# A change to a kernel

A Trainium2 kernel in Tile. Each change is traced through the code before it is run; then its result is given, and at the end why.

## The kernel

This version passes the check below.

~~~python
from contextlib import ExitStack
import concourse.bass as bass
import concourse.tile as tile
from concourse import mybir
from concourse.bass import ts
from concourse.masks import make_causal_mask, make_identity
from concourse._compat import with_exitstack
F32 = mybir.dt.float32
F32R = mybir.dt.float32r
U8 = mybir.dt.uint8
AF = mybir.ActivationFunctionType
ALU = mybir.AluOpType
AX = mybir.AxisListType
ROTARY_BASE = 10000.0
INFTY_APPROX = 1e30
LN_EPS = 1e-5
@with_exitstack
def kernel_body(
    ctx: ExitStack,
    tc: tile.TileContext,
    x: bass.AP,
    wq: bass.AP,
    wk: bass.AP,
    wv: bass.AP,
    wo: bass.AP,
    k0: bass.AP,
    k1: bass.AP,
    k2: bass.AP,
    s0: bass.AP,
    s1: bass.AP,
    s2: bass.AP,
    cos_t: bass.AP,
    sin_t: bass.AP,
    out: bass.AP,
):
    nc = tc.nc
    P = 128
    B, T, M = x.shape
    H, D = wq.shape[1], wq.shape[2]
    HD = H * D
    F0, F1 = k0.shape[1], k1.shape[1]
    NT = T // P
    NM = M // P
    NF0, NF1 = F0 // P, F1 // P
    VH = 512 // D
    HALF = D // 2
    N_SLOTS = B * H
    wpool = ctx.enter_context(tc.tile_pool(name="weights", bufs=1))
    cpool = ctx.enter_context(tc.tile_pool(name="consts", bufs=1))
    xpool = ctx.enter_context(tc.tile_pool(name="x", bufs=2))
    npool = ctx.enter_context(tc.tile_pool(name="xn", bufs=1))
    hpool = ctx.enter_context(tc.tile_pool(name="ffn", bufs=1))
    work = ctx.enter_context(tc.tile_pool(name="work", bufs=2))
    small = ctx.enter_context(tc.tile_pool(name="small", bufs=8))
    ps_mm = ctx.enter_context(tc.tile_pool(name="ps_mm", bufs=2, space=bass.MemoryType.PSUM))
    ps_s = ctx.enter_context(tc.tile_pool(name="ps_s", bufs=2, space=bass.MemoryType.PSUM))
    ps_t = ctx.enter_context(tc.tile_pool(name="ps_t", bufs=2, space=bass.MemoryType.PSUM))
    ps_y = ctx.enter_context(tc.tile_pool(name="ps_y", bufs=1, space=bass.MemoryType.PSUM))
    def load_x(b):
        t = xpool.tile([P, NT, M], F32, tag="x", name=f"x_{b}")
        nc.sync.dma_start(t, x[b].rearrange("(c p) m -> p c m", p=P))
        return t
    xs = {0: xpool.tile([P, NT, M], F32, tag="x", name="x_0")}
    for c in range(NT):
        (nc.scalar if c % 2 else nc.sync).dma_start(xs[0][:, c, :], x[0, ts(c, P), :])
    wv_sb = wpool.tile([P, NM, HD], F32, tag="wv", name="wv_sb")
    wq_sb = wpool.tile([P, NM, HD], F32, tag="wq", name="wq_sb")
    wk_sb = wpool.tile([P, NM, HD], F32, tag="wk", name="wk_sb")
    def load_w(engine, sb, w, h0, h1):
        engine.dma_start(
            sb[:, :, h0 * D : h1 * D],
            w[:, h0:h1, :].rearrange("(c p) h d -> p c (h d)", p=P),
        )
    cos_sb = cpool.tile([P, T], F32, tag="cos", name="cos_sb")
    sin_sb = cpool.tile([P, T], F32, tag="sin", name="sin_sb")
    s_sb = cpool.tile([P, 3], F32, tag="s", name="s_sb")
    k0_sb = [
        hpool.tile([P, 2, F0], U8, tag="h1h", name=f"k0_{c}", bufs=2) for c in range(NM)
    ]
    k1_sb = work.tile([P, NF0, F1], U8, tag="v", name="k1_sb")
    k2_sb = hpool.tile([P, NF1, M], U8, tag="h1l", name="k2_sb", bufs=2)
    wo_sb = wpool.tile([P, H, M], F32, tag="wo", name="wo_sb")
    load_w(nc.sync, wq_sb, wq, 0, 2)
    load_w(nc.scalar, wk_sb, wk, 0, 2)
    nc.sync.dma_start(cos_sb, cos_t)
    nc.scalar.dma_start(sin_sb, sin_t)
    for i, s in enumerate((s0, s1, s2)):
        nc.scalar.dma_start(s_sb[:, i : i + 1], s.partition_broadcast(P))
    load_w(nc.sync, wv_sb, wv, 0, VH)
    for c in range(NM):
        nc.sync.dma_start(k0_sb[c], k0.rearrange("(i c p) f -> c p i f", p=P, c=NM)[c])
    load_w(nc.sync, wq_sb, wq, 2, H)
    load_w(nc.sync, wk_sb, wk, 2, H)
    nc.sync.dma_start(k1_sb, k1.rearrange("(c p) f -> p c f", p=P))
    load_w(nc.sync, wv_sb, wv, VH, H)
    nc.sync.dma_start(wo_sb, wo.rearrange("h d m -> d h m"))
    nc.sync.dma_start(k2_sb, k2.rearrange("(c p) f -> p c f", p=P))
    ident = cpool.tile([P, P], F32, tag="ident", name="ident")
    make_identity(nc, ident)
    causal = cpool.tile([P, P], F32, tag="causal", name="causal")
    make_causal_mask(nc, causal, mask_val=-INFTY_APPROX)
    half_sb = cpool.tile([P, NT], F32, tag="half", name="half_sb")
    nc.gpsimd.memset(half_sb, -0.5)
    w0_sb = wpool.tile([P, NM, F0], F32R, tag="w0", name="w0_sb")
    w1_sb = wpool.tile([P, NF0, F1], F32R, tag="w1", name="w1_sb")
    w2_sb = wpool.tile([P, NF1, M], F32R, tag="w2", name="w2_sb")
    sg_sb = cpool.tile([P, 3], F32, tag="sg", name="sg_sb")
    sg2_sb = cpool.tile([P, 3], F32, tag="sg2", name="sg2_sb")
    nsg_sb = cpool.tile([P, 3], F32, tag="nsg", name="nsg_sb")
    ab_sb = cpool.tile([P, 3], F32, tag="ab", name="ab_sb")
    c_sb = cpool.tile([P, 1], F32, tag="c", name="c_sb")
    def make_scales():
        neg = small.tile([P, 3], F32, tag="neg", name="neg", bufs=1)
        nc.vector.tensor_scalar(neg, s_sb, 0.0, None, ALU.is_lt)
        nc.vector.tensor_scalar(sg_sb, s_sb, 0.0, None, ALU.is_gt)
        nc.vector.tensor_tensor(sg_sb, sg_sb, neg, ALU.subtract)
        nc.vector.tensor_scalar(sg2_sb, sg_sb, 2.0, None, ALU.mult)
        nc.vector.tensor_scalar(nsg_sb, sg_sb, -1.0, None, ALU.mult)
        nc.vector.tensor_tensor(ab_sb, s_sb, sg_sb, ALU.mult)
        nc.vector.tensor_scalar(c_sb, ab_sb[:, 0:1], ab_sb[:, 1:2], 8.0, ALU.mult, ALU.mult)
        nc.vector.tensor_tensor(c_sb, c_sb, ab_sb[:, 2:3], ALU.mult)
    def make_w0():
        for c in range(NM):
            kb = hpool.tile([P, F0], F32, tag="h0h", name=f"kb_{c}")
            nc.vector.tensor_scalar(kb, k0_sb[c][:, 1, :], sg_sb[:, 0:1], None, ALU.mult)
            nc.vector.scalar_tensor_tensor(
                w0_sb[:, c, :], k0_sb[c][:, 0, :], sg_sb[:, 0:1], kb, ALU.mult, ALU.subtract
            )
    def make_w1(reduced, raised):
        for c in range(NF0):
            if c % 2:
                behind(nc.scalar.activation(
                    w1_sb[:, c, :], k1_sb[:, c, :], AF.Identity,
                    bias=nsg_sb[:, 1:2], scale=sg2_sb[:, 1:2],
                ), raised)
            else:
                behind(nc.vector.tensor_scalar(
                    w1_sb[:, c, :], k1_sb[:, c, :], sg2_sb[:, 1:2], sg_sb[:, 1:2],
                    ALU.mult, ALU.subtract,
                ), reduced)
    def make_w2(reduced):
        behind(nc.vector.tensor_scalar(
            w2_sb, k2_sb, sg2_sb[:, 2:3], sg_sb[:, 2:3], ALU.mult, ALU.subtract
        ), reduced)
    def behind(instruction, after):
        if after is not None:
            tc.add_manual_dep(instruction.ins, after.ins.name, mybir.DependencyInfo(
                mybir.DependencyClass.NoSync, mybir.DependencyReason.DATA
            ), reason="in its slot")
    xns, xnTs, halves = {}, {}, {}
    def layernorm(b, after=None):
        xt = xs[b]
        st = small.tile([P, NT, nc.vector.BN_STATS_DIM], F32, tag="st", name=f"st_{b}", bufs=2)
        mv = small.tile([P, NT, nc.vector.BN_AGGR_DIM], F32, tag="mv", name=f"mv_{b}", bufs=2)
        for c in range(NT):
            begun = nc.vector.bn_stats(st[:, c, :], xt[:, c, :])
            behind(begun, after)
            nc.vector.bn_aggr(mv[:, c, :], st[:, c, :])
        rs = small.tile([P, NT], F32, tag="rs", name=f"rs_{b}", bufs=2)
        nc.gpsimd.tensor_scalar(rs, mv[:, :, 1], LN_EPS, None, ALU.add)
        raised = nc.gpsimd.tensor_tensor(rs, rs, half_sb, ALU.pow)
        xn = npool.tile([P, NT, M], F32, tag="xn", name=f"xn_{b}")
        for c in range(NT):
            nc.vector.tensor_scalar(
                xn[:, c, :], xt[:, c, :], mv[:, c, 0:1], rs[:, c : c + 1],
                ALU.subtract, ALU.mult,
            )
        xns[b] = xn
        return raised
    def transpose_xn(b):
        xn = xns.pop(b)
        xnT = npool.tile([P, NM, T], F32, tag="xnT", name=f"xnT_{b}")
        xh = npool.tile([P, NM, T], F32R, tag="xh", name=f"xh_{b}")
        xl = npool.tile([P, NM, T], F32R, tag="xl", name=f"xl_{b}")
        xnTs[b], halves[b] = xnT, (xh, xl)
        ready = []
        for m in range(NM):
            pt = ps_t.tile([P, T], F32, tag="t", name=f"pxn_{b}_{m}")
            for c in range(NT):
                nc.tensor.transpose(pt[:, ts(c, P)], xn[:, c, ts(m, P)], ident)
            nc.vector.tensor_copy(xnT[:, m, :], pt)
            if b == 0 and m == NM - 1:
                make_scales()
            ready.append(pt)
            if b or m:
                for n, pt in enumerate(ready, m + 1 - len(ready)):
                    nc.scalar.activation(xh[:, n, :], pt, AF.Identity, scale=c_sb)
                    nc.vector.scalar_tensor_tensor(
                        xl[:, n, :], xnT[:, n, :], c_sb, xh[:, n, :].bitcast(F32),
                        ALU.mult, ALU.subtract,
                    )
                ready.clear()
            yield
    vts, qks, probs, oTs = {}, {}, {}, {}
    def project_v(b, g):
        xnT = xnTs[b]
        vt = work.tile([P, NT, VH * D], F32, tag="v", name=f"v_{b}_{g}")
        vts[b, g] = vt
        for c in range(NT):
            pv = ps_mm.tile([P, T], F32, tag="mm", name=f"pv_{b}_{g}_{c}")
            for m in range(NM):
                nc.tensor.matmul(
                    pv, xnT[:, m, ts(c, P)], wv_sb[:, m, ts(g, VH * D)],
                    start=(m == 0), stop=(m == NM - 1),
                )
            nc.scalar.copy(vt[:, c, :], pv)
            yield
    def project_qk(g):
        b, h = divmod(g, H)
        res = []
        for name, w in (("q", wq_sb), ("k", wk_sb)):
            pq = ps_mm.tile([P, T], F32, tag="mm", name=f"p{name}_{b}_{h}")
            for m in range(NM):
                nc.tensor.matmul(
                    pq, w[:, m, ts(h, D)], xnTs[b][:, m, :],
                    start=(m == 0), stop=(m == NM - 1),
                )
            sw = work.tile([P, T], F32, tag="sw", name=f"sw{name}_{b}_{h}")
            nc.scalar.copy(sw[0:HALF, :], pq[HALF:D, :])
            nc.scalar.copy(sw[HALF:D, :], pq[0:HALF, :])
            rt = work.tile([P, T], F32, tag=f"{name}T", name=f"{name}T_{b}_{h}")
            nc.vector.tensor_tensor(rt, pq, cos_sb, ALU.mult)
            nc.gpsimd.tensor_tensor(sw, sw, sin_sb, ALU.mult)
            nc.gpsimd.tensor_tensor(rt, rt, sw, ALU.add)
            res.append(rt)
        qks[g] = res
    def score_row(g, ic):
        qT, kT = qks[g]
        n = (ic + 1) * P
        ps = ps_s.tile([P, T], F32, tag="s", name=f"s_{g}_{ic}")
        nc.tensor.matmul(ps[:, :n], qT[:, ts(ic, P)], kT[:, :n], start=True, stop=True)
        nc.vector.tensor_tensor(ps[:, ts(ic, P)], ps[:, ts(ic, P)], causal, ALU.add)
        nmax = small.tile([P, 1], F32, tag="nmax", name=f"nmax_{g}_{ic}")
        reduced = nc.vector.tensor_reduce(nmax, ps[:, :n], AX.X, ALU.max, negate=True)
        p = work.tile([P, n], F32, tag=f"p{ic}", name=f"p_{g}_{ic}")
        l = small.tile([P, 1], F32, tag="l", name=f"l_{g}_{ic}")
        raised = nc.scalar.activation(p, ps[:, :n], AF.Exp, bias=nmax, accum_out=l)
        rl = small.tile([P, 1], F32, tag="rl", name=f"rl_{g}_{ic}")
        nc.vector.reciprocal(rl, l)
        nc.gpsimd.tensor_scalar(p, p, rl, 1.0, ALU.mult, ALU.mult)
        probs.setdefault(g, []).append(p)
        return reduced, raised
    def transpose_p(g, jc, pts):
        n = (NT - jc) * P
        pt = ps_t.tile([P, T], F32, tag="t", name=f"pp_{g}_{jc}")
        for ic in range(jc, NT):
            nc.tensor.transpose(pt[:, ts(ic - jc, P)], probs[g][ic][:, ts(jc, P)], ident)
        pT = work.tile([P, n], F32, tag=f"pT{jc}", name=f"pT_{g}_{jc}")
        if jc % 2 == 0:
            nc.vector.tensor_copy(pT, pt[:, :n])
        else:
            nc.scalar.copy(pT, pt[:, :n])
        pts.append(pT)
    def attend(g, pts):
        b, h = divmod(g, H)
        vt = vts[b, h // VH]
        po = ps_t.tile([P, T], F32, tag="t", name=f"po_{g}")
        for jc in range(NT):
            nc.tensor.matmul(
                po[:, jc * P :], vt[:, jc, ts(h % VH, D)], pts[jc],
                start=(jc == 0), stop=(jc == NT - 1),
            )
        oT = work.tile([P, T], F32, tag="oT", name=f"oT_{g}")
        nc.vector.tensor_copy(oT, po)
        oTs[g] = oT
        del probs[g]
    ys, y_done = {}, {}
    N_Y = H + 2 * NF1
    def add_y(b, lhsT, rhs):
        if b not in ys:
            ys[b] = [
                ps_y.tile([P, 2, M], F32, tag=f"y{i}", name=f"y{i}_{b}")
                for i in range(NT // 2)
            ]
            y_done[b] = [0] * NT
        for c in range(NT):
            nc.tensor.matmul(
                ys[b][c // 2][:, c % 2, :], lhsT[:, ts(c, P)], rhs,
                start=(y_done[b][c] == 0 and c % 2 == 0), stop=(y_done[b][c] == N_Y - 1),
                skip_group_check=True,
            )
            y_done[b][c] += 1
            yield
    def project_o(g):
        b, h = divmod(g, H)
        for _ in add_y(b, oTs.pop(g), wo_sb[:, h, :]):
            pass
    def store(b):
        assert y_done[b] == [N_Y] * NT
        xt = xs.pop(b)
        for i in range(NT // 2):
            rows = xt[:, 2 * i : 2 * i + 2, :]
            nc.vector.tensor_tensor(rows, rows, ys[b][i], ALU.add)
            nc.sync.dma_start(
                out[b, 2 * i * P : 2 * (i + 1) * P, :].rearrange("(c p) m -> p c m", p=P),
                rows,
            )
    h0s, h1s = {}, {}
    def ffn0(b, f):
        if f == 0:
            h0s[b] = [
                hpool.tile([P, NF0, T], F32R, tag=f"h0{n}", name=f"h0{n}_{b}") for n in "hl"
            ]
        ph = ps_mm.tile([P, T], F32, tag="mm", name=f"ph0_{b}_{f}")
        for c in range(NM):
            for i in range(2):
                nc.tensor.matmul(
                    ph, w0_sb[:, c, ts(f, P)], halves[b][i][:, c, :],
                    start=(c == 0 and i == 0), stop=(c == NM - 1 and i == 1),
                )
                if c < NM - 1 or i == 0:
                    yield
        hi, lo = h0s[b][0][:, f, :], h0s[b][1][:, f, :]
        nc.scalar.activation(hi, ph, AF.Relu)
        nc.vector.scalar_tensor_tensor(lo, ph, 0.0, hi.bitcast(F32), ALU.max, ALU.subtract)
        yield
    def ffn1(b, f):
        ph = ps_mm.tile([P, T], F32, tag="mm", name=f"ph1_{b}_{f}")
        for c in range(NF0):
            for i in range(2):
                nc.tensor.matmul(
                    ph, w1_sb[:, c, ts(f, P)], h0s[b][i][:, c, :],
                    start=(c == 0 and i == 0), stop=(c == NF0 - 1 and i == 1),
                )
                if c < NF0 - 1 or i == 0:
                    yield
        hi = hpool.tile([P, T], F32R, tag="h1h", name=f"h1h_{b}_{f}", bufs=2)
        lo = hpool.tile([P, T], F32R, tag="h1l", name=f"h1l_{b}_{f}", bufs=2)
        nc.scalar.activation(hi, ph, AF.Relu)
        nc.vector.scalar_tensor_tensor(lo, ph, 0.0, hi.bitcast(F32), ALU.max, ALU.subtract)
        h1s[b, f] = (hi, lo)
        yield
    def ffn2(b, f):
        for r in h1s.pop((b, f)):
            yield from add_y(b, r, w2_sb[:, f, :])
    def some(gen, n):
        for _ in range(n):
            if next(gen, gen) is gen:
                return
    def rest(*gens):
        for gen in gens:
            for _ in gen:
                pass
    def scale_wq(engine, h0, h1, after):
        for c in range(NM):
            cols = wq_sb[:, c, h0 * D : h1 * D]
            if engine is nc.scalar:
                behind(engine.mul(cols, cols, 1.0 / D), after)
            else:
                behind(engine.tensor_scalar(cols, cols, 1.0 / D, None, ALU.mult), after)
    def turn(g, part, pts):
        if 0 <= g < N_SLOTS:
            transpose_p(g, 2 * part, pts)
            transpose_p(g, 2 * part + 1, pts)
    def first_slot():
        l0 = [ffn0(0, f) for f in range(NF0)]
        project_qk(1)
        pv = project_v(0, 0)
        next(pv)
        next(pv)
        for ic in range(NT):
            reduced, raised = score_row(0, ic)
            rest(l0[ic])
            next(pv, None)
        scale_wq(nc.scalar, 2, H, raised)
        rest(*l0[NT:])
        make_w1(reduced, raised)
    def slot_of_head_0(g):
        b = g // H
        pts = []
        if b < B:
            l0 = [ffn0(b, f) for f in range(NF0)]
            project_qk(g + 1)
        else:
            l0 = [iter(())] * NF0
        last = ffn2(b - 1, NF1 - 1)
        for ic in range(NT):
            if b < B:
                score_row(g, ic)
            if ic == 0:
                rest(ffn2(b - 1, NF1 - 2))
            elif ic == 1:
                rest(ffn1(b - 1, NF1 - 1))
            else:
                rest(l0[ic - 2])
        turn(g - 1, 0, pts)
        rest(l0[2])
        project_o(g - 2)
        rest(l0[3])
        turn(g - 1, 1, pts)
        rest(l0[4])
        attend(g - 1, pts)
        rest(l0[5])
        some(last, NT)
        rest(l0[6], last, l0[7])
    def slot_of_head_1(g):
        b = g // H
        pts = []
        if b < B:
            project_qk(g + 1)
            xs_next(b + 1)
            tile = ffn1(b, 0)
        else:
            tile = iter(())
        for ic, n in enumerate((0, 4, 3, 3)):
            if b < B:
                reduced, _ = score_row(g, ic)
            if ic == 0 and g > 1:
                project_o(g - 2)
            some(tile, n)
        if g == 1:
            make_w2(reduced)
        turn(g - 1, 0, pts)
        some(tile, 4)
        turn(g - 1, 1, pts)
        rest(tile)
        if g - 1 < N_SLOTS:
            attend(g - 1, pts)
        if b:
            store(b - 1)
    def slot(g):
        b, h = divmod(g, H)
        pts = []
        if g + 1 < N_SLOTS:
            project_qk(g + 1)
        tile = ffn1(b, h - 1)
        turned = transpose_xn(b + 1) if h == H - 2 and b + 1 < B else iter(())
        for ic in range(NT):
            reduced, _ = score_row(g, ic)
            if ic == 0:
                rest(ffn2(b, h - 2))
            else:
                some(tile, 4)
            if ic % 2 == 0:
                next(turned, None)
        turn(g - 1, 0, pts)
        project_o(g - 2)
        turn(g - 1, 1, pts)
        rest(tile)
        attend(g - 1, pts)
        if h == 2:
            for gv in range(1, HD // (VH * D)):
                rest(project_v(b, gv))
        if b + 1 < B:
            if h == H - 4:
                layernorm(b + 1, reduced)
            if h == H - 1:
                rest(project_v(b + 1, 0))
    def xs_next(b):
        if b < B:
            xs[b] = load_x(b)
    with tc.manual_schedule(engines={mybir.EngineType.PE}):
        with tc.manual_schedule(engines={mybir.EngineType.DVE}):
            scale_wq(nc.gpsimd, 0, 2, layernorm(0))
            rest(transpose_xn(0))
            project_qk(0)
            make_w0()
        first_slot()
        for g in range(1, N_SLOTS + 2):
            (slot_of_head_0, slot_of_head_1, slot)[min(g % H, 2)](g)
_INS = [
    "L0_attn_x", "L0_attn_wq", "L0_attn_wk", "L0_attn_wv", "L0_attn_wo",
    "L0_ffn_k0", "L0_ffn_k1", "L0_ffn_k2", "L0_ffn_s0", "L0_ffn_s1", "L0_ffn_s2",
]
_OUTS = [((16, 512, 256), "float32")]
def _rope_tables(length, width):
    import numpy as np
    half = width // 2
    freqs = np.power(
        np.float32(ROTARY_BASE), -np.arange(half, dtype=np.float32) / np.float32(half)
    ).astype(np.float32)
    radians = freqs[:, None] * np.arange(length, dtype=np.float32)[None, :]
    cos, sin = np.cos(radians), np.sin(radians)
    return (
        np.concatenate([cos, cos]).astype(np.float32),
        np.concatenate([-sin, sin]).astype(np.float32),
    )
def kernel(**inputs):
    import numpy as _np
    import concourse.bacc as _bacc
    import concourse.tile as _tile
    from concourse import mybir as _mybir
    from concourse.bass_utils import run_bass_kernel_spmd as _run
    nc = _bacc.Bacc("TRN2", target_bir_lowering=False, num_devices=1)
    arrays, args = {}, []
    def give(name, a):
        arrays[name] = a
        args.append(nc.dram_tensor(name, a.shape, _mybir.dt.from_np(a.dtype), kind="ExternalInput").ap())
    for name in _INS:
        give(f"in_{name}_dram", _np.ascontiguousarray(inputs[name]))
    length = inputs["L0_attn_x"].shape[1]
    width = inputs["L0_attn_wq"].shape[2]
    for name, a in zip(("cos", "sin"), _rope_tables(length, width)):
        give(f"{name}_dram", a)
    for i, (shape, dtype) in enumerate(_OUTS):
        dt = _mybir.dt.from_np(_np.dtype(dtype))
        args.append(nc.dram_tensor(f"out_{i}_dram", shape, dt, kind="ExternalOutput").ap())
    with _tile.TileContext(nc) as tc:
        kernel_body(tc, *args)
    r = _run(nc, [arrays], core_ids=[0])
    got = tuple(r.results[0][f"out_{i}_dram"] for i in range(len(_OUTS)))
    return got[0]
~~~

## The check

Each version is built for the chip and then run in the instruction-level simulator with its race detector on. The run must end, and the outputs must be finite and agree with the reference within bounds. A version can fail by a data race, a semaphore race, a deadlock, NaN or inf, wrong values, a read of memory that it has not written, or a refusal by the build. The simulator fills memory that was never written with NaN and refuses most reads of bytes that still belong to an earlier tile. Tile gives a tile its slot at its first write; tiles of one tag take their slots in the order in which the code first writes them, while other ready work may be reordered; a deadlock over slots is found when the kernel is built. The race detector takes semaphore waits and drains, with what follows from them, as order. Queue order serves between TensorE's matmuls and transposes, except in the row-tile case below; on another engine it does not order a compute instruction's write after an earlier compute instruction's read, whatever the distance. It also counts as data races, when nothing orders them, two engines on one PSUM bank and 32-partition quadrant, reads included; two matmuls from different row tiles of one tiling mode into one bank and quadrant; and two Pool instructions in which different Q7 cores both read or both write the same 16 partitions, the cores being counted from each operand's start partition. A wait on an engine's compute instruction covers its earlier compute instructions. Most reads of SBUF or PSUM bytes last written under another tensor's name are refused, padding included.

## Change 1, to the kernel above

~~~diff
--- before.py
+++ after.py
@@ -52,9 +52,9 @@
     hpool = ctx.enter_context(tc.tile_pool(name="ffn", bufs=1))
     work = ctx.enter_context(tc.tile_pool(name="work", bufs=2))
     small = ctx.enter_context(tc.tile_pool(name="small", bufs=8))
-    ps_mm = ctx.enter_context(tc.tile_pool(name="ps_mm", bufs=2, space=bass.MemoryType.PSUM))
+    ps_mm = ctx.enter_context(tc.tile_pool(name="ps_mm", bufs=3, space=bass.MemoryType.PSUM))
     ps_s = ctx.enter_context(tc.tile_pool(name="ps_s", bufs=2, space=bass.MemoryType.PSUM))
-    ps_t = ctx.enter_context(tc.tile_pool(name="ps_t", bufs=2, space=bass.MemoryType.PSUM))
+    ps_t = ctx.enter_context(tc.tile_pool(name="ps_t", bufs=1, space=bass.MemoryType.PSUM))
     ps_y = ctx.enter_context(tc.tile_pool(name="ps_y", bufs=1, space=bass.MemoryType.PSUM))
     def load_x(b):
         t = xpool.tile([P, NT, M], F32, tag="x", name=f"x_{b}")
@@ -191,7 +191,12 @@
                     )
                 ready.clear()
             yield
-    vts, qks, probs, oTs = {}, {}, {}, {}
+    Q = 32
+    NQ = P // Q
+    NB = NT * (NT + 1) // 2
+    vts, qks, zts, pTs, oTs = {}, {}, {}, {}, {}
+    def block(ic, jc):
+        return ic * (ic + 1) // 2 + jc
     def project_v(b, g):
         xnT = xnTs[b]
         vt = work.tile([P, NT, VH * D], F32, tag="v", name=f"v_{b}_{g}")
@@ -232,38 +237,41 @@
         nc.vector.tensor_tensor(ps[:, ts(ic, P)], ps[:, ts(ic, P)], causal, ALU.add)
         nmax = small.tile([P, 1], F32, tag="nmax", name=f"nmax_{g}_{ic}")
         reduced = nc.vector.tensor_reduce(nmax, ps[:, :n], AX.X, ALU.max, negate=True)
-        p = work.tile([P, n], F32, tag=f"p{ic}", name=f"p_{g}_{ic}")
+        p = work.tile([P, n], F32, tag=f"p{ic}", name=f"p_{g}_{ic}", bufs=1)
         l = small.tile([P, 1], F32, tag="l", name=f"l_{g}_{ic}")
         raised = nc.scalar.activation(p, ps[:, :n], AF.Exp, bias=nmax, accum_out=l)
         rl = small.tile([P, 1], F32, tag="rl", name=f"rl_{g}_{ic}")
         nc.vector.reciprocal(rl, l)
         nc.gpsimd.tensor_scalar(p, p, rl, 1.0, ALU.mult, ALU.mult)
-        probs.setdefault(g, []).append(p)
+        if ic == 0:
+            zts[g] = work.tile([P, NQ, NB, Q], F32, tag="z", name=f"z_{g}")
+        nc.vector.transpose(
+            zts[g][:, :, block(ic, 0) : block(ic + 1, 0), :].rearrange("p j c a -> p c j a"),
+            p.rearrange("p (c j a) -> p c j a", j=NQ, a=Q),
+        )
         return reduced, raised
-    def transpose_p(g, jc, pts):
-        n = (NT - jc) * P
-        pt = ps_t.tile([P, T], F32, tag="t", name=f"pp_{g}_{jc}")
-        for ic in range(jc, NT):
-            nc.tensor.transpose(pt[:, ts(ic - jc, P)], probs[g][ic][:, ts(jc, P)], ident)
-        pT = work.tile([P, n], F32, tag=f"pT{jc}", name=f"pT_{g}_{jc}")
-        if jc % 2 == 0:
-            nc.vector.tensor_copy(pT, pt[:, :n])
-        else:
-            nc.scalar.copy(pT, pt[:, :n])
-        pts.append(pT)
-    def attend(g, pts):
+    def spread(g):
+        zs = zts.pop(g)
+        pT = work.tile([P, NQ, NB, Q], F32, tag="pT", name=f"pT_{g}")
+        for i in range(NQ):
+            for j in range(NQ):
+                nc.sync.dma_start(pT[ts(j, Q), i, :, :], zs[ts(i, Q), j, :, :])
+        pTs[g] = pT
+    def attend(g):
+        if not 0 <= g < N_SLOTS:
+            return
         b, h = divmod(g, H)
-        vt = vts[b, h // VH]
+        vt, pT = vts[b, h // VH], pTs.pop(g)
         po = ps_t.tile([P, T], F32, tag="t", name=f"po_{g}")
         for jc in range(NT):
-            nc.tensor.matmul(
-                po[:, jc * P :], vt[:, jc, ts(h % VH, D)], pts[jc],
-                start=(jc == 0), stop=(jc == NT - 1),
-            )
+            for ic in range(jc, NT):
+                nc.tensor.matmul(
+                    po[:, ts(ic, P)], vt[:, jc, ts(h % VH, D)], pT[:, :, block(ic, jc), :],
+                    start=(jc == 0 and ic == 0), stop=(jc == ic), skip_group_check=True,
+                )
         oT = work.tile([P, T], F32, tag="oT", name=f"oT_{g}")
         nc.vector.tensor_copy(oT, po)
         oTs[g] = oT
-        del probs[g]
     ys, y_done = {}, {}
     N_Y = H + 2 * NF1
     def add_y(b, lhsT, rhs):
@@ -348,10 +356,6 @@
                 behind(engine.mul(cols, cols, 1.0 / D), after)
             else:
                 behind(engine.tensor_scalar(cols, cols, 1.0 / D, None, ALU.mult), after)
-    def turn(g, part, pts):
-        if 0 <= g < N_SLOTS:
-            transpose_p(g, 2 * part, pts)
-            transpose_p(g, 2 * part + 1, pts)
     def first_slot():
         l0 = [ffn0(0, f) for f in range(NF0)]
         project_qk(1)
@@ -362,12 +366,12 @@
             reduced, raised = score_row(0, ic)
             rest(l0[ic])
             next(pv, None)
+        spread(0)
         scale_wq(nc.scalar, 2, H, raised)
         rest(*l0[NT:])
         make_w1(reduced, raised)
     def slot_of_head_0(g):
         b = g // H
-        pts = []
         if b < B:
             l0 = [ffn0(b, f) for f in range(NF0)]
             project_qk(g + 1)
@@ -383,19 +387,16 @@
                 rest(ffn1(b - 1, NF1 - 1))
             else:
                 rest(l0[ic - 2])
-        turn(g - 1, 0, pts)
-        rest(l0[2])
+        if b < B:
+            spread(g)
         project_o(g - 2)
-        rest(l0[3])
-        turn(g - 1, 1, pts)
-        rest(l0[4])
-        attend(g - 1, pts)
-        rest(l0[5])
+        rest(l0[2], l0[3])
+        attend(g - 1)
+        rest(l0[4], l0[5])
         some(last, NT)
         rest(l0[6], last, l0[7])
     def slot_of_head_1(g):
         b = g // H
-        pts = []
         if b < B:
             project_qk(g + 1)
             xs_next(b + 1)
@@ -410,17 +411,14 @@
             some(tile, n)
         if g == 1:
             make_w2(reduced)
-        turn(g - 1, 0, pts)
-        some(tile, 4)
-        turn(g - 1, 1, pts)
+        if b < B:
+            spread(g)
         rest(tile)
-        if g - 1 < N_SLOTS:
-            attend(g - 1, pts)
+        attend(g - 1)
         if b:
             store(b - 1)
     def slot(g):
         b, h = divmod(g, H)
-        pts = []
         if g + 1 < N_SLOTS:
             project_qk(g + 1)
         tile = ffn1(b, h - 1)
@@ -433,11 +431,10 @@
                 some(tile, 4)
             if ic % 2 == 0:
                 next(turned, None)
-        turn(g - 1, 0, pts)
+        spread(g)
         project_o(g - 2)
-        turn(g - 1, 1, pts)
         rest(tile)
-        attend(g - 1, pts)
+        attend(g - 1)
         if h == 2:
             for gv in range(1, HD // (VH * D)):
                 rest(project_v(b, gv))
~~~

### Trace

1. Hunks in order.
 - Pools: `ps_mm` goes from 2 to 3 bufs, and `ps_t` from 2 to 1.
 - New `Q`, `NQ`, `NB`, `zts`, `pTs` and `block`.
 - `score_row`: tags `p{ic}` get bufs=1, a new tag `z` [P,4,10,32] appears, and a VectorE transpose is added.
 - `transpose_p` is replaced by `spread`, which issues 16 sync DMAs into tag `pT`.
 - `attend` becomes ten block matmuls into `po` (tag `t`).
 - `turn` is removed, and `spread(g)` is placed in every slot.

2. Sizes. The output gives B=16, T=512, M=256, so NT=4 and NM=2. `l0[7]` gives NF0=8. `ffn1(b, h - 1)` together with `NF1 - 1` gives NF1=H. The partition use of heads gives D=128, so VH=4. `h == H - 4` must be reached in `slot` (h at least 2), which with groups of 4 heads gives H=8.

3. PSUM banks. `ps_mm` has 3, `ps_s` 2, `ps_t` 1, and `ps_y` has tags y0 and y1 of 2 KiB each, so 2. The sum is 8 of 8, which fits exactly.

4. SBUF bytes per partition, small tiles padded to 32:
 - weights: 3·8192 + 8192 (wo) + 8192 (w0) + 32768 (w1) + 8192 (w2) = 81920
 - consts: 5120 + 7·32 = 5344
 - x: 8192
 - xn: 16384
 - ffn: 32768 + 8192 = 40960
 - work: v 16384, sw 4096, qT 4096, kT 4096, p 5120, z 10240, pT 10240, oT 4096 = 58368
 - small: 768 + 32 + 192 + 64 + 64 = 1120

 It fits by about 500 bytes, as long as nothing unseen takes more.

5. Is the blockwise transpose right? VectorE transposes 32×32 blocks, so z[32i+r, j, blk, s] = p[32i+s, 128·jc + 32j + r]. The DMA `pT[ts(j, Q), i, :, :]` from `zs[ts(i, Q), j, :, :]` gives pT[32j+r, i, blk, s] the same value: key 32j+r, query 32i+s. `pT[:, :, block(ic, jc), :]` reads 4×32 queries in order. Blocks run 0 for ic=0, 1..2, 3..5 and 6..9, so all ten are written before `spread`. The values agree. Each DMA keeps its partition in dim 0 and has 32 partitions. The Trainium skill's VectorE page gives the 32×32 form but does not state a dtype limit for it.

6. Do the accumulation flags hold in `po`? Start is set only at (jc=0, ic=0), and by the Trainium skill's PSUM page this clears the bits of the whole bank in the quadrants written, here all four. The blocks (0,1), (0,2) and (0,3) then find clear bits and overwrite. jc=1 adds to ic=1..3, jc=2 to ic=2..3, and jc=3 to ic=3. No second start occurs in the bank while the group is open. This closes on `start=(jc == 0 and ic == 0)`.

7. Can `p` with one buffer stall? p_{g,ic} is read by the VectorE transpose issued in the same `score_row`. The next writer is the Exp of g+1, which comes later, so its release does not depend on anything after that writer. z and pT have two slots. `attend(g-1)` follows `spread(g)` in program order, so pT_{g} occupies the second slot while pT_{g-1} is still held. pT_{g+1} comes after `attend(g-1)`. Two slots are enough.

8. Does `ps_t` with one slot serve every user? In later slots, `po` is copied to `oT` by VectorE immediately after its matmuls. For b>0, `transpose_xn` has `if b or m:` true at each m, so each pt gets its copy, activation and subtract before the next pt. c_sb exists by then, and the stepping through `next(turned, None)` leaves no pt unread. That part holds.

9. The b=0 call, `rest(transpose_xn(0))`, is different. At m=0, pxn_0_0 is first written by `nc.tensor.transpose(pt[:, ts(c, P)], ...)`, takes the only slot, and is read by `nc.vector.tensor_copy(xnT[:, m, :], pt)`. Then `ready.append(pt)` runs, and `if b or m:` is false, so the ScalarE reader is not issued yet. At m=1, pxn_0_1 is allocated and its four TensorE transposes are issued. After them come the copy to xnT[:,1,:], `make_scales()`, and the loop over `ready`, which holds both tiles: `nc.scalar.activation(xh[:, n, :], pt, AF.Identity, scale=c_sb)` with n=0 reads pxn_0_0.

10. Who frees the slot for pxn_0_1? A tile's release depends on all its accessors, and those of pxn_0_0 include the n=0 activation. That activation needs c_sb, whose writers are the last two VectorE instructions of `make_scales`. Could those run early? Their data needs are only s_sb, so a free scheduler could hoist them. However, the call sits inside `with tc.manual_schedule(engines={mybir.EngineType.DVE}):`, which keeps VectorE in written order. In that order `tensor_copy(xnT[:, 1, :], pt)` precedes `make_scales()`.

11. The chain closes on itself. The pxn_0_1 transposes wait for the slot of pxn_0_0. That slot waits for the n=0 activation, which waits for c_sb. c_sb is queued behind the VectorE copy of pxn_0_1, and that copy waits for the pxn_0_1 transposes. Before the change the second `ps_t` slot broke this chain, because pxn_0_1 took slot 1 at once. With `bufs=1` no other line breaks it, as `make_scales` has its only call at `m == NM - 1`, which is m=1.

12. Remaining places. `project_o(g - 2)` uses the oT from `attend(g-2)` of the previous slot, and two oT buffers suffice. At g=N_SLOTS `attend` still serves g-1=127, and at N_SLOTS+1 the guard returns. The third `ps_mm` slot only loosens waits. Nothing here is met before step 11.

13. Weighing. The cycle over the single `ps_t` slot comes in the prologue, before any head is scored. It holds on every schedule that respects the manual VectorE order, and slot deadlocks are found when the kernel is built. The tight SBUF sum and the 4-D transpose operand are only possible refusals. The forecast is a deadlock at pxn_0_1.

Verdict before the run: it deadlocks (chance of passing: 4 in 100).

### Result

The version deadlocked.

~~~text
DeadlockException: Deadlock detected!
Tile pxn_0_1_173 (needed by I-174, InstMatmult from kernel.py::180) is waiting for a slot of tag 't' of pool 'ps_t' (bufs=1); all of that tag's slots are held by pxn_0_0_167.
Tile x_2_1596 (needed by I-1597, InstDMACopy from kernel.py::61) is waiting for a slot of tag 'x' of pool 'x' (bufs=2); all of that tag's slots are held by x_0_88, x_1_410.
If the tiles on a line above must be live at the same time, raise bufs= for their tag or give some of them another tag.
  line 495, in kernel: with _tile.TileContext(nc) as tc:
~~~

## Trying a fix

Step 11 found it: `pxn_0_1` (I-174) waits for the one `ps_t` slot, held by `pxn_0_0`. `c_sb` must be computed ahead of the second VectorE copy, so `make_scales()` moves to m=0 and the single slot stays. The `x_2` wait is likely downstream.

~~~diff
--- before.py
+++ after.py
@@ -180,5 +180,5 @@
                 nc.tensor.transpose(pt[:, ts(c, P)], xn[:, c, ts(m, P)], ident)
             nc.vector.tensor_copy(xnT[:, m, :], pt)
-            if b == 0 and m == NM - 1:
+            if b == 0 and m == 0:
                 make_scales()
             ready.append(pt)
~~~

In VectorE's written order the scales now follow the copy of `pxn_0_0` and need only `s_sb`. ScalarE can then read `pxn_0_0` and free its slot before the second group of transposes. No space or buffer count changes. The remaining risks are those the deadlock hid: the 4-D VectorE transpose and the reordered block reads in `attend`. The buffer order traced for `z` and `pT` looks sound. Chance of passing: 76 in 100.

The patched version passed the check.

The run confirms that calling `make_scales()` at m=0 breaks the cycle with `ps_t` at one slot, and both waits are gone; the patched version was not run on a chip. The patch cures the fault. It gives up the second copy's independence of the `s_sb` loads. "must be computed ahead" holds only while both b=0 tiles share one slot. A call before `rest(transpose_xn(0))` looks equivalent, untested.

## Why change 1 failed

The rule comes from how Tile releases slots: a slot is taken at a tile's first write and stays held until every accessor of that tile is done, those issued after the next tile's first write included. Such a late reader is harmless only if neither it nor anything it needs is queued behind the tile that waits for the slot, and `manual_schedule` fixes that queue on VectorE. Before the change the second `ps_t` slot protected these lines: both b=0 tiles could be live together, so the late `c_sb` cost nothing.

On a chip. The build stops while the instructions are being ordered, so no program exists and nothing reaches a chip.

The trace in hindsight. Steps 9 to 11 decided it, and they hold. The SBUF total recounts to 212288 of about 212,800 bytes, and PSUM to 3+2+1+2 = 8 banks. Step 2 rested on inference: the values H=8, NF0=8 and D=128 are not printed as shapes, though the indexing fits them. The pass of the patched version settles, for the build and simulator, the doubts left in step 13: the tight SBUF sum and the 4-D operands of the VectorE transpose. It also supports the block layout of step 5, the single start flag of step 6 and the buffer counts of steps 7, 8 and 12.

To carry over. When a change lowers the bufs of a tag, in PSUM or SBUF, check every user of the tag, the prologue included, for a tile whose last reader is issued after the first write of the tile that must take its slot. Then check whether that reader, or work it depends on, is queued by a manually ordered engine behind an instruction that waits for that later tile.
